# A change to a kernel

A Trainium2 kernel in raw Bass. Each change is traced through the code before it is run; then its result is given, and at the end why.

## The inputs

The reference program's inputs, by name, type and shape:

~~~text
x: float32 [8, 256, 256]
ctx_1024: float32 [8, 256, 256]
L0_xattn_Wq: float32 [256, 256]
L0_xattn_bq: float32 [256]
L0_xattn_Wk: float32 [256, 256]
L0_xattn_bk: float32 [256]
L0_xattn_Wv: float32 [256, 256]
L0_xattn_bv: float32 [256]
L0_xattn_Wo: float32 [256, 256]
L0_xattn_bo: float32 [256]
L0_ffn_router_w1: float32 [256, 128]
L0_ffn_router_w2: float32 [128, 16]
L0_ffn_w1: float32 [16, 256, 512]
L0_ffn_w2: float32 [16, 256, 512]
L0_ffn_w3: float32 [16, 512, 256]
L1_xattn_Wq: float32 [1024, 256]
L1_xattn_bq: float32 [1024]
L1_xattn_Wk: float32 [1024, 256]
L1_xattn_bk: float32 [1024]
L1_xattn_Wv: float32 [1024, 256]
L1_xattn_bv: float32 [1024]
L1_xattn_Wo: float32 [256, 1024]
L1_ffn_router_w: float32 [8, 256]
L1_ffn_w1: float32 [256, 3072]
L1_ffn_w2: float32 [3072, 256]
L2_ffn_ln_gamma: float32 [256]
L2_ffn_ln_beta: float32 [256]
L2_ffn_fc1_q: int32 [256, 1024]
L2_ffn_fc1_scales: float32 [2, 1024]
L2_ffn_fc1_bias: float32 [1024]
L2_ffn_fc2_q: int32 [1024, 256]
L2_ffn_fc2_scales: float32 [8, 256]
L2_ffn_fc2_bias: float32 [256]
L3_xattn_in_proj_weight: float32 [768, 256]
L3_xattn_in_proj_bias: float32 [768]
L3_xattn_out_proj_weight: float32 [256, 256]
L3_xattn_out_proj_bias: float32 [256]
L3_ffn_weight: float32 [256, 256]
L3_ffn_bias: float32 [256]
~~~

## The kernel

This version passes the check below. Parts that the changes do not touch are left out, as marked.

~~~python
from contextlib import ExitStack
import concourse.bass as bass
from concourse import mybir
P = 128
F32 = mybir.dt.float32
F32R = mybir.dt.float32r
I32 = mybir.dt.int32
U32 = mybir.dt.uint32
ALU = mybir.AluOpType
ACT = mybir.ActivationFunctionType
AX = mybir.AxisListType
B, S, D = 8, 256, 256
TILES = B * S // P
KC = D // P
TB = S // P
EPS = 1e-5
BANK = 512
def first(n):
    return isinstance(n, int) and n == 0
def after(engine, sem, n):
    if not (isinstance(n, int) and n <= 0):
        engine.wait_ge(sem, n)
class Chip:
    pass
def norm_stats(nc, dve, src, sem, buf, tile0, n, count, at=0):
    for j in range(n):
        last = nc.vector.bn_stats(buf.stats[:, at + j, :], src[:, tile0 + j, :])
    last.then_inc(sem["stats"], 1)
    dve.wait_ge(sem["stats"], count + 1)
    nc.vector.memset(buf.veps[:, at:at + n], EPS)
    for j in range(n):
        last = nc.vector.bn_aggr(buf.mv[:, at + j, :], buf.stats[:, at + j, :])
    last.then_inc(sem["aggr"], 1)
    dve.wait_ge(sem["aggr"], count + 1)
    nc.vector.tensor_tensor(buf.veps[:, at:at + n], buf.veps[:, at:at + n], buf.mv[:, at:at + n, 1], ALU.add).then_inc(sem["veps"], 1)
def norm_rstd(nc, pool, chip, sem, buf, n, count, at=0):
    pool.wait_ge(sem["veps"], count + 1)
    nc.gpsimd.tensor_tensor(buf.rstd[:, at:at + n], buf.veps[:, at:at + n], chip.minus_half[:, 0:n], ALU.pow).then_inc(sem["rstd"], 1)
def norm_apply(nc, dve, src, sem, buf, tile0, n, count, out, sem_out, at=0):
    dve.wait_ge(sem["rstd"], count + 1)
    for j in range(n):
        last = nc.vector.tensor_scalar(out[:, j, :], src[:, tile0 + j, :], buf.mv[:, at + j, 0:1], buf.rstd[:, at + j:at + j + 1],
                                       ALU.subtract, ALU.mult)
# ... lines 44 to 58 left out
def norm_buffers(nc, ctx, stage, n):
    buf = Bufs()
    buf.stats = ctx.enter_context(nc.sbuf_tensor(f"{stage}_stats", [P, n, 6], F32))
    buf.mv = ctx.enter_context(nc.sbuf_tensor(f"{stage}_mv", [P, n, 2], F32))
    buf.veps = ctx.enter_context(nc.sbuf_tensor(f"{stage}_veps", [P, n], F32))
    buf.rstd = ctx.enter_context(nc.sbuf_tensor(f"{stage}_rstd", [P, n], F32))
    return buf
def head_attention(nc, chip, stage, w, prefetch):
    H, HD = 16, 64
    SCALE = HD ** -0.5
    E = H * HD
    NCH = E // P
    HPC = P // HD
# ... lines 72 to 78 stand in the diff
    NV = TB * E // BANK
    STEP = {"hT": 6, ("k", 0): 7, ("q", 0): 8, ("k", 1): 10, ("q", 1): 11, ("v", 0): 12, ("k", 2): 13, ("v", 1): 14, ("q", 2): 15,
# ... lines 81 to 88 stand in the diff
    def unit(u):
        c, qt = divmod(u, TB)
        return c, (2 * c, 2 * c + 1), qt
    def rows(h):
        return (slice(0, HD), slice(HD, P)) if h % 2 == 0 else (slice(HD, P), slice(0, HD))
    COPIES = {"k": 6, "q": 4}
    def rounds_at(s, b, more, delay=0):
        if first(b):
            own = [name for name in rounds if name in FIRST_STEP and FIRST_STEP[name] + delay == s]
        else:
            own = [name for name in rounds if STEP[name] + delay == NU + s]
        return [(name, b) for name in own] + [(name, b + 1) for name in rounds if more and STEP[name] + delay == s]
    with ExitStack() as ctx:
        def sb(name, shape, dt=F32):
            return ctx.enter_context(nc.sbuf_tensor(f"{stage}_{name}", shape, dt))
        def pb(name, shape):
            return ctx.enter_context(nc.psum_tensor(f"{stage}_{name}", shape, F32))
        nb = norm_buffers(nc, ctx, stage, TB)
        hn = sb("hn", [P, TB, D])
        hT_hi, hT_lo = sb("hT_hi", [P, KC, S], F32R), sb("hT_lo", [P, KC, S], F32R)
        ctxT = sb("ctxT", [P, KC, S])
        ctx_hi, ctx_lo = sb("ctx_hi", [P, KC, S], F32R), sb("ctx_lo", [P, KC, S], F32R)
        k_hi = sb("k_hi", [P, H, S], F32R)
        k_lo = sb("k_lo", [P, H, S], F32R)
        q2 = sb("q2", [P, H, S], F32R)
        fresh = {what: [sb(f"{what}_fresh_{n}", [P, CPR, S], F32R) for n in ("hi", "lo")] for what in "kq"}
# ... lines 115 to 134 stand in the diff
        def placed(f, what, i):
            return sem[f"{what}_placed{i}"], 16 * COPIES[what] * (f + 1)
        def consumed(f, name):
            if name == "hT":
                return sem["hT_lo"], f + 1
            what, i = name
# ... lines 141 to 146 stand in the diff
            def context(f):
                if not first(f):
                    sp.wait_ge(sem["ctx_lo"], f)
                for kc in range(KC):
                    sp.dma_start(ctxT[:, kc, :], chip.ctxT_dram[kc * P:(kc + 1) * P, bass.ds(f * S, S)]).then_inc(sem["ctx"], 16)
# ... lines 152 to 156 left out
            def place(f, what, i):
                sp.wait_ge(sem[what + "_lo"], f * NCH + (i + 1) * CPR)
                hi, lo = fresh[what]
                for half in range(2):
# ... lines 161 to 163 left out
                    for to, at, part in copies:
                        sp.dma_start(to[at, heads, :].bitcast(F32), part[own, :, :].bitcast(F32)).then_inc(placed(f, what, i)[0], 16)
            def places(b, more, part=None):
                for s in range(NU):
                    for name, f in rounds_at(s, b, more, delay=1):
                        if name != "hT" and name[0] != "v":
                            place(f, *name)
                    if s == LAG + 2 and part is not None:
                        prefetch.part(sp, sem["wload"], part)
                    if s == CTX_STEP and b + 2 < B:
                        context(b + 2)
            sp.wait_ge(sem["zeros"], 1)
            for what in "kq":
                place(0, what, 0)
# ... lines 178 to 185 stand in the diff
            sp.wait_ge(sem["wload"], 16 * n)
        @block.tensor
        def _(pe):
            def claim(f, name):
                r = rounds.index(name)
                if r >= NPB:
                    pe.wait_ge(*consumed(f, rounds[r - NPB]))
                elif not first(f):
                    last_of_bank = rounds[r::NPB][-1]
                    pe.wait_ge(*consumed(f - 1, last_of_bank))
                    if r == OUT:
                        after(pe, sem["xadd"], f - 1)
                return ps_p[r % NPB]
            def front(f, name):
                if name == "hT":
                    pe.wait_ge(sem["hn"], f + 1)
                else:
                    if name == ("k", 0):
                        pe.wait_ge(sem["ctx_lo"], f + 1)
                    if name == ("q", 0):
                        pe.wait_ge(sem["hT_lo"], f + 1)
                    W, W_hi, W_lo = weights[name[0]]
# ... lines 208 to 213 left out
                elif name[0] == "v":
                    half, j = divmod(name[1], TB)
                    passes = [(c, wt, kc) for c, wt in ((ctx_hi, W_hi), (ctx_hi, W_lo), (ctx_lo, W_hi)) for kc in range(KC)]
# ... lines 217 to 219 left out
                else:
                    hi, lo = (ctx_hi, ctx_lo) if name[0] == "k" else (hT_hi, hT_lo)
                    passes = [(wt, x, kc) for wt, x in ((W_hi, hi), (W_hi, lo), (W_lo, hi)) for kc in range(KC)]
# ... lines 223 to 228 left out
            def scores(b, u):
                c, hh, qt = unit(u)
# ... lines 231 to 233 left out
                after(pe, sem["prob"], b * NU + u + 1 - NB)
                for i in range(2):
                    q = q2[:, hh[i], qt * P:(qt + 1) * P]
                    nc.tensor.matmul(ps_score[u % NB][:, i, :], q, k_hi[:, hh[i], :], start=True, stop=False)
                    last = nc.tensor.matmul(ps_score[u % NB][:, i, :], q, k_lo[:, hh[i], :], start=False, stop=True)
                last.then_inc(sem["score"], 1)
            def transposes(b, u):
                pe.wait_ge(sem["probn"], b * NU + u + 1)
                after(pe, sem["probT"], b * NU + u - 1)
                for i in range(2):
                    for kc in range(KC):
                        last = nc.tensor.transpose(ps_T[u % 2][:, kc, i, :], prob[:, u % NPROB, i, kc * P:(kc + 1) * P], chip.ident[:, :])
                last.then_inc(sem["T"], 1)
            def weighted_values(b, c):
# ... lines 248 to 269 stand in the diff
                    scores(b, s)
                    if s >= LAG:
                        transposes(b, s - LAG)
                    elif not first(b):
                        transposes(b - 1, NU + s - LAG)
                    if s == OUT_STEP and not first(b):
                        output(b - 1)
                    if s > LAG and (s - LAG) % TB == 0:
                        weighted_values(b, (s - LAG) // TB - 1)
                    elif s <= LAG and (NU + s - LAG) % TB == 0 and not first(b):
                        weighted_values(b - 1, (NU + s - LAG) // TB - 1)
# ... lines 281 to 284 left out
            pe.wait_ge(sem["zeros"], 1)
# ... lines 286 to 296 left out
        def _(dve):
            def context_low(f):
                dve.wait_ge(sem["ctx_hi"], f + 1)
                nc.vector.tensor_tensor(ctx_lo[:, :, :], ctxT[:, :, :], ctx_hi[:, :, :].bitcast(F32), ALU.subtract).then_inc(sem["ctx_lo"], 1)
            def hT_low(f):
                dve.wait_ge(sem["hT_hi"], f + 1)
                nc.vector.tensor_tensor(hT_lo[:, :, :], ps_p[0][:, :].rearrange("p (k s) -> p k s", k=KC), hT_hi[:, :, :].bitcast(F32),
                                        ALU.subtract).then_inc(sem["hT_lo"], 1)
            def low_part(what, f, c):
                if c % CPR == 0:
                    dve.wait_ge(sem[what + "_hi"], f * NCH + c + CPR)
                k, o = rounds.index((what, c // CPR)) % NPB, c % CPR
                (hi, lo), bias = fresh[what], (w.bk if what == "k" else w.bq)
                nc.vector.scalar_tensor_tensor(lo[:, o, :], ps_p[k][:, o * S:(o + 1) * S], bias[:, c:c + 1], hi[:, o, :].bitcast(F32),
                                               ALU.add, ALU.subtract).then_inc(sem[what + "_lo"], 1)
            def place_v(f, i):
# ... lines 313 to 319 stand in the diff
                elif name[0] == "v":
                    place_v(f, name[1])
                else:
                    for c in range(name[1] * CPR, (name[1] + 1) * CPR):
                        low_part(name[0], f, c)
            def largest(b, u):
                dve.wait_ge(sem["score"], b * NU + u + 1)
                nc.vector.tensor_reduce(nmax[:, u % NPROB, :], ps_score[u % NB][:, :, :], AX.X, ALU.max, negate=True).then_inc(sem["nmax"], 1)
            def normalise(b, u):
                dve.wait_ge(sem["prob"], b * NU + u + 1)
                nc.vector.reciprocal(rinv[:, u % NPROB, :], rsum[:, u % NPROB, :]).then_inc(sem["rinv"], 1)
                dve.wait_ge(sem["rinv"], b * NU + u + 1)
# ... lines 332 to 337 stand in the diff
                nc.vector.tensor_tensor(xt, xt, ps_p[OUT][:, :].rearrange("p (j d) -> p j d", j=TB), ALU.add).then_inc(sem["xadd"], 1)
            def batch(b, more):
                for s in range(NU):
                    largest(b, s)
                    for name, f in rounds_at(s, b, more, delay=1):
                        read_round(f, name)
                    if s >= 1:
# ... lines 345 to 350 stand in the diff
                                dve.wait_ge(back, 16)
                        norm_stats(nc, dve, chip.x, sem, nb, (b + 1) * TB, TB, b + 1)
                    if more and s == 2:
                        norm_apply(nc, dve, chip.x, sem, nb, (b + 1) * TB, TB, b + 1, hn, sem["hn"])
                    if s == OUT_STEP + 1 and not first(b):
# ... lines 356 to 359 left out
            norm_stats(nc, dve, chip.x, sem, nb, 0, TB, 0)
            norm_apply(nc, dve, chip.x, sem, nb, 0, TB, 0, hn, sem["hn"])
            context_low(0)
            for name in early:
                read_round(0, name)
            batch(0, True)
            with dve.Fori(1, B - 1) as b:
# ... lines 367 to 372 stand in the diff
            def context_high(f):
                act.wait_ge(sem["ctx"], 16 * KC * (f + 1))
                if not first(f):
                    act.wait_ge(*projected(f - 1, ("v", NV - 1)))
                nc.scalar.copy(ctx_hi[:, :, :], ctxT[:, :, :]).then_inc(sem["ctx_hi"], 1)
            def hT_high(f):
                act.wait_ge(*projected(f, "hT"))
                nc.scalar.copy(hT_hi[:, :, :], ps_p[0][:, :].rearrange("p (k s) -> p k s", k=KC)).then_inc(sem["hT_hi"], 1)
            def high_part(what, f, c):
                act.wait_ge(*projected(f, (what, c // CPR)))
                k, o = rounds.index((what, c // CPR)) % NPB, c % CPR
# ... lines 384 to 388 left out
                hi, bias = fresh[what][0], (w.bk if what == "k" else w.bq)
                nc.scalar.activation(hi[:, o, :], ps_p[k][:, o * S:(o + 1) * S], ACT.Identity, bias=bias[:, c:c + 1]).then_inc(sem[what + "_hi"], 1)
# ... lines 391 to 396 left out
            def exponentials(b, u):
                act.wait_ge(sem["nmax"], b * NU + u + 1)
                for i in range(2):
                    last = nc.scalar.activation(prob[:, u % NPROB, i, :], ps_score[u % NB][:, i, :], ACT.Exp,
                                                bias=nmax[:, u % NPROB, i:i + 1], accum_out=rsum[:, u % NPROB, i:i + 1])
                last.then_inc(sem["prob"], 1)
            def keep_probT(b, u):
                c, hh, qt = unit(u)
                act.wait_ge(sem["T"], b * NU + u + 1)
                if qt == 0:
                    after(act, sem["pv"], b * NCH + c - 1)
# ... lines 408 to 414 stand in the diff
                        read_round(f, name)
                    if s >= LAG:
                        keep_probT(b, s - LAG)
                    elif not first(b):
                        keep_probT(b - 1, NU + s - LAG)
                    exponentials(b, s)
                    if s > LAG and (s - LAG) % TB == 0:
                        keep_output(b, (s - LAG) // TB - 1)
                    elif s <= LAG and (NU + s - LAG) % TB == 0 and not first(b):
                        keep_output(b - 1, (NU + s - LAG) // TB - 1)
# ... lines 425 to 430 left out
            last.then_inc(sem["zeros"], 1)
# ... lines 432 to 435 left out
            with act.Fori(1, B - 1) as b:
                batch(b, True)
            batch(B - 1, False)
            for u in range(NU - LAG, NU + 1):
                if u < NU:
                    keep_probT(B - 1, u)
                if u % TB == 0:
                    keep_output(B - 1, u // TB - 1)
        @block.gpsimd
# ... lines 445 to 451 stand in the diff
    SCALE = HD ** -0.5
    E = H * HD
    NCH = E // P
    NPAIR = H // 2
    NT = B * NPAIR
    PPU = 4
# ... lines 458 to 463 left out
    NPT = 4
    NO = 4
    NV = 3
    NPROJ = 3
    LAG = 7
    HALF = 64
    K1, K2 = 3 * HD, 3 * HD + 2
    STRIP = 2 * HD
# ... lines 472 to 499 left out
    with ExitStack() as ctx:
        def sb(name, shape, dt=F32):
            return ctx.enter_context(nc.sbuf_tensor(f"{stage}_{name}", shape, dt))
        def pb(name, shape):
            return ctx.enter_context(nc.psum_tensor(f"{stage}_{name}", shape, F32))
        nb = norm_buffers(nc, ctx, stage, TB)
        hn = sb("hn", [P, TB, D])
        hT_hi, hT_lo = sb("hT_hi", [P, KC, S], F32R), sb("hT_lo", [P, KC, S], F32R)
        ctxT = sb("ctxT", [P, KC, S])
        ctx_hi, ctx_lo = sb("ctx_hi", [P, KC, S], F32R), sb("ctx_lo", [P, KC, S], F32R)
        W_hi = [sb(f"W{kind}_hi", [P, KC, E], F32R) for kind in "qkv"]
        weights = {kind: (W, hi, lo) for kind, W, hi, lo in zip("qkv", (w.WqT, w.WkT, w.WvT), W_hi, (w.Wq_lo, w.Wk_lo, w.Wv_lo))}
        k_hi, k_lo, q_hi, q_lo = (sb(n, [P, NCH, S], F32R) for n in ("k_hi", "k_lo", "q_hi", "q_lo"))
        qa, ka = (sb(n, [P, RING, PPU, S], F32R) for n in ("qa", "ka"))
        vb = sb("vb", [P, NV, TB, H, STRIP])
        probT = sb("probT", [P, NPT, 2, KC, S])
        osb = sb("osb", [P, NO, S])
        on = sb("on", [P, 2, TB, P])
        oT = sb("oT", [P, NCH, TB, P])
        nmax = sb("nmax", [P, 2, TB, 2 * PPU])
        m_hi, m_lo = (sb(n, [2 * PPU, 2, S], F32R) for n in ("m_hi", "m_lo"))
        rinv = sb("rinv", [P, 2, 2 * TB * PPU])
# ... lines 522 to 527 left out
        ps_o = pb("o", [P, S])
        ps_proj = [pb(f"proj{i}", [P, BANK]) for i in range(NPROJ)]
        sem = stage_semaphores(nc, chip, stage,
                               "stats aggr veps rstd hn ones bq W_hi W_lo ctx ctx_hi ctx_lo xbias wload late x_next x_rest "
                               "hTp qp kp vp mTp OTp BTp outp hT_hi hT_lo q_hi q_lo k_hi k_lo vb m_hi m_lo rinv on oT xadd "
                               "score nmax st exp pv osb qrow0 qrow1 qrow2 qrow3 krow0 krow1 krow2 krow3 mrow0 mrow1"
                               + (" l_stats l_aggr l_veps l_rstd l_hn amax qscale iscale v grid unit low big t_ up upp step rows_ "
                                  "XTp linp kept l_xbias l_xadd stored" if linear else ""))
# ... lines 536 to 549 left out
                after(sp, sem["ctx_lo"], f)
                for kc in range(KC):
                    sp.dma_start(ctxT[:, kc, :], chip.ctxT_dram[kc * P:(kc + 1) * P, f * S:(f + 1) * S]).then_inc(sem["ctx"], 16)
# ... lines 553 to 584 left out
        def _(pe):
            def project(kind, n):
# ... lines 587 to 591 left out
                    pe.wait_ge(sem["hn"], n + 1)
# ... lines 593 to 595 left out
                elif kind in "qkv":
# ... lines 597 to 600 left out
                        pe.wait_ge(sem["hT_lo"], n + 1)
                    else:
                        pe.wait_ge(sem["ctx_lo"], n + 1)
                    h_hi, h_lo = (hT_hi, hT_lo) if kind == "q" else (ctx_hi, ctx_lo)
                    for o in range(2):
                        if kind == "v":
                            passes = [(h[:, kc, o * P:(o + 1) * P], W[:, kc, :]) for h, W, kc in three(h_hi, h_lo, hi, lo)]
                        else:
                            passes = [(W[:, kc, o * P:(o + 1) * P], h[:, kc, :]) for W, h, kc in three(hi, lo, h_hi, h_lo)]
# ... lines 610 to 612 left out
                    pe.wait_ge(sem["nmax"], 2 * PPU * (n + 1))
# ... lines 614 to 637 left out
                        pe.wait_ge(sem["late"], 16 * len(late))
                    pe.wait_ge(sem["oT"], NCH * (n + 1))
# ... lines 640 to 643 left out
            def scores_and_shifted(T, t, i):
# ... lines 645 to 652 left out
                        pe.wait_ge(sem["nmax"], 2 * (T - 1) + i + 1)
# ... lines 654 to 659 left out
                for half in range(2):
                    if now:
                        rows = slice(i * HALF, i * HALF + K1)
                        last_s = nc.tensor.matmul(ps_s[i][:, half, :], qa[rows, u % RING, j, half * P:(half + 1) * P], ka[rows, u % RING, j, :],
                                                  start=True, stop=True)
                    if behind:
                        rows = slice(o * HALF, o * HALF + K2)
# ... lines 667 to 669 left out
                    last_s.then_inc(sem["score"], 1)
# ... lines 671 to 675 left out
                    pe.wait_ge(sem["vb"], f + 1)
# ... lines 677 to 682 left out
                last.then_inc(sem["pv"], 1)
# ... lines 684 to 692 left out
        def _(dve):
            def weights_low(kind):
                W, hi, lo = weights[kind]
                dve.wait_ge(sem["W_hi"], "kqv".index(kind) + 1)
# ... lines 697 to 702 left out
                dve.wait_ge(sem["hT_hi"], f + 1)
                nc.vector.tensor_tensor(hT_lo[:, :, :], bank("hT", f)[:, :].rearrange("p (k s) -> p k s", k=KC),
                                        hT_hi[:, :, :].bitcast(F32), ALU.subtract).then_inc(sem["hT_lo"], 1)
            def low_part(kind, f):
                lo, hi, bias = (k_lo, k_hi, w.bk) if kind == "k" else (q_lo, q_hi, w.bq)
# ... lines 708 to 723 left out
                nc.vector.reciprocal(rinv[:, u % 2, :], heads[:, :, HD]).then_inc(sem["rinv"], 1)
                after(dve, sem["BTp"], u - 1)
                dve.wait_ge(sem["rinv"], u + 1)
# ... lines 727 to 732 left out
                dve.wait_ge(sem["score"], 2 * t + i + 1)
                nc.vector.tensor_reduce(nmax[:, u % 2, :, i * PPU + j], ps_s[i][:, :, :], AX.X, ALU.max, negate=True).then_inc(sem["nmax"], 1)
# ... lines 735 to 762 left out
                    dve.wait_ge(sem["xadd"], i)
# ... lines 764 to 769 left out
                        dve.wait_ge(sem["wload"], 32)
# ... lines 771 to 823 left out
                            dve.wait_ge(sem["x_rest"], 16)
                        norm_stats(nc, dve, chip.x, sem, nb, f * TB, TB, f)
                    if T == 8 * f + APPLY:
                        after(dve, sem["hTp"], f)
                        norm_apply(nc, dve, chip.x, sem, nb, f * TB, TB, f, hn, sem["hn"])
# ... lines 829 to 834 left out
        def _(act):
# ... lines 836 to 838 left out
                    nc.scalar.activation(hi[:, :, :], W, ACT.Copy, scale=SCALE).then_inc(sem["W_hi"], 1)
                else:
                    nc.scalar.copy(hi[:, :, :], W).then_inc(sem["W_hi"], 1)
            def context_high(f):
                act.wait_ge(sem["ctx"], 16 * KC * (f + 1))
                after(act, sem["vp"], f)
                nc.scalar.copy(ctx_hi[:, :, :], ctxT[:, :, :]).then_inc(sem["ctx_hi"], 1)
            def hT_high(f):
                act.wait_ge(sem["hTp"], f + 1)
                after(act, sem["qp"], f)
                nc.scalar.copy(hT_hi[:, :, :], bank("hT", f)[:, :].rearrange("p (k s) -> p k s", k=KC)).then_inc(sem["hT_hi"], 1)
            def high_part(kind, f):
                hi, bias = (k_hi, w.bk) if kind == "k" else (q_hi, w.bq)
# ... lines 852 to 864 left out
                after(act, sem["pv"], GPB * (f - NV + 1))
# ... lines 866 to 871 left out
            def place_maxima(u, t):
                part, name = (m_hi, "m_hi") if t == 0 else (m_lo, "m_lo")
# ... lines 874 to 880 left out
            def keep_oT(u):
                b, c = divmod(u, UPB)
                if u == 0 and late:
                    act.wait_ge(sem["late"], 16 * len(late))
                act.wait_ge(sem["BTp"], u + 1)
                after(act, sem["outp"], b)
                nc.scalar.activation(oT[:, c, :, :], bank("BT", u)[:, 0:S].rearrange("p (q s) -> p q s", q=TB), ACT.Identity,
                                     bias=w.bv[:, c:c + 1]).then_inc(sem["oT"], 1)
            def keep_output(n):
                act.wait_ge(sem["pv"], n + 1)
# ... lines 891 to 894 left out
                after(act, sem["pv"], (t - NPT) // PPG + 1)
# ... lines 896 to 916 left out
                act.dma_start(dst, src).then_inc(sem["late"], 16)
            for dst, src in x_rest[1:]:
                act.dma_start(dst, src).then_inc(sem["x_rest"], 16)
# ... lines 920 to 944 left out
                    loads = prefetch(act, sem["wload"])
            act.wait_ge(sem["wload"], 16 * loads)
# ... lines 947 to 952 left out
                        pool.wait_ge(sem["late"], 16 * len(late))
                    pool.wait_ge(sem["hn"], b + 1)
# ... lines 955 to 958 left out
                pool.wait_ge(sem["ctx_hi"], f + 1)
                nc.gpsimd.tensor_tensor(ctx_lo[:, :, :], ctxT[:, :, :], ctx_hi[:, :, :].bitcast(F32), ALU.subtract).then_inc(sem["ctx_lo"], 1)
# ... lines 961 to 1002 left out
def expert_choice_ffn(nc, chip, stage, w, prefetch, heads):
    E, CAP, FF = 16, 64, 512
    RH = 128
    NF = FF // P
    SLOTS = B * CAP // P
# ... lines 1008 to 1011 left out
    with ExitStack() as ctx:
        def sb(name, shape, dt=F32):
            return ctx.enter_context(nc.sbuf_tensor(f"{stage}_{name}", shape, dt))
        def pb(name, shape):
            return ctx.enter_context(nc.psum_tensor(f"{stage}_{name}", shape, F32))
        nb = norm_buffers(nc, ctx, stage, TILES)
        hn = sb("hn", [P, TILES, D])
        hT = sb("hT", [P, KC, B * S])
        routerT = sb("routerT", [P, B * S])
        prob = sb("prob", [P, S])
        nmax = sb("nmax", [P, 1])
        rsum = sb("rsum", [P, 1])
        rinv = sb("rinv", [P, 1])
# ... lines 1025 to 1033 left out
        rows = hn[:, 0:2 * SLOTS, :].rearrange("p (q s) d -> p q s d", q=2)
# ... lines 1035 to 1040 left out
        W_hi = [w.high, sb("W_hi", [P, 3 * KC * FF], F32R)[:, :]]
# ... lines 1042 to 1047 left out
        sem = stage_semaphores(nc, chip, stage,
                   "stats aggr veps rstd hn hTp hT hidden routerT logit top next nmax exp slotp slot "
                   "saved heads_hi heads_lo rows_due gathered0 gathered1 rowsTp rowsT up gate y y_hi y_lo rowsT_lo W_hi W_lo down weighted added wload raw")
# ... lines 1051 to 1161 left out
        def _(dve):
# ... lines 1163 to 1226 left out
            def heads_low():
                for n, what in enumerate("kqv"):
                    W, W_hi, W_lo = heads[what]
# ... lines 1230 to 1263 left out
        def _(act):
# ... lines 1265 to 1279 left out
            def high(e, f):
# ... lines 1281 to 1293 left out
            def heads_high():
                act.wait_ge(sem["wload"], heads["loads"])
                for what in "kqv":
                    W, W_hi, W_lo = heads[what]
# ... lines 1298 to 1367 left out
def context_attention(nc, chip, stage, prefetch, w, q):
    with ExitStack() as ctx:
        def sb(name, shape, dt=F32):
            return ctx.enter_context(nc.sbuf_tensor(f"{stage}_{name}", shape, dt))
        def pb(name, shape):
            return ctx.enter_context(nc.psum_tensor(f"{stage}_{name}", shape, F32))
        nb = norm_buffers(nc, ctx, stage, TB)
# ... lines 1375 to 1378 left out
        prob = sb("prob", [P, TB, S])
        probT = sb("probT", [P, KC, TB, P])
        nmax = sb("nmax", [P, TB])
        rsum = sb("rsum", [P, TB])
        rinv = sb("rinv", [P, TB])
# ... lines 1384 to 1386 left out
        ps_o = pb("o", [P, TB, D])
# ... lines 1388 to 1454 left out
        def _(dve):
# ... lines 1456 to 1463 left out
            def stats(f):
# ... lines 1465 to 1552 left out
def quantised_front(nc, chip, ctx, stage, w):
# ... lines 1554 to 1556 left out
    def sb(name, shape, dt=F32):
        return ctx.enter_context(nc.sbuf_tensor(f"{stage}_{name}", shape, dt))
    def pb(name, shape):
        return ctx.enter_context(nc.psum_tensor(f"{stage}_{name}", shape, F32))
# ... lines 1561 to 1615 left out
def quantised_ffn(nc, chip, stage, w, prefetch, q):
    F = 1024
    NF = F // P
    with ExitStack() as ctx:
        def sb(name, shape, dt=F32):
            return ctx.enter_context(nc.sbuf_tensor(f"{stage}_{name}", shape, dt))
        def pb(name, shape):
            return ctx.enter_context(nc.psum_tensor(f"{stage}_{name}", shape, F32))
        na, h, hT_hi, hT_lo, sa, sem = q.na, q.h, q.hT_hi, q.hT_lo, q.sa, q.sem
# ... lines 1625 to 1628 left out
        W_hi, W_lo = q.W_hi, q.W_lo
# ... lines 1630 to 1718 left out
        def _(pool):
# ... lines 1720 to 1725 left out
                xt = chip.x[:, bass.ds(g * GT, GT), :]
                nc.gpsimd.tensor_tensor(xt, xt, h[:, :, :], ALU.add).then_inc(sem["xres"], 1)
            residual(0)
            with pool.Fori(1, GROUPS) as g:
# ... lines 1730 to 1736 stand in the diff
    NFT = FF // P
    NCH = sum(WIDTHS) // P
    NP = 2 * TILES
    NT = NP + E - 1
    NROW, NZ, NQ = 6, 4, 2
    PIECES = 12
# ... lines 1743 to 1745 left out
    with ExitStack() as ctx:
        def sb(name, shape, dt=F32):
            return ctx.enter_context(nc.sbuf_tensor(f"{stage}_{name}", shape, dt))
        def pb(name, shape):
            return ctx.enter_context(nc.psum_tensor(f"{stage}_{name}", shape, F32))
        stats = sb("stats", [P, TILES, 6])
        mv = sb("mv", [P, TILES, 2])
        veps = sb("veps", [P, TILES])
        rstd = sb("rstd", [P, TILES])
# ... lines 1755 to 1759 left out
        score = sb("score", [P, TILES, E])
# ... lines 1761 to 1765 left out
        both = sb("both", [P, TILES, E])
# ... lines 1767 to 1777 left out
        col = sb("col", [P, NP, P], F32R)
        tile_of = sb("tile_of", [P, NP, 2, NT], F32R)
        owned = sb("owned", [P, NT])
        pair = sb("pair", [P, NT])
# ... lines 1782 to 1788 left out
        rows = hn[:, 0:NROW, :]
# ... lines 1790 to 1795 left out
        ps_T = [pb(f"T{i}", [P, GN]) for i in range(2)]
        ps_u = [pb(f"u{i}", [P, FF]) for i in range(2)]
        ps_y = [pb(f"y{i}", [P, NFT, P]) for i in range(2)]
        ps_z = [pb(f"z{i}", [P, BANK]) for i in range(2)]
# ... lines 1800 to 1806 stand in the diff
        W1_hi, W1_lo = w.W1_hi, w.W1_lo
        W2_lo = w.W2_lo.rearrange("p f d -> p (f d)")
        c_col, c_tri = route[:, 0:P], route[:, P:2 * P]
# ... lines 1810 to 1814 left out
        def piece(n):
            if n < PIECES // 2:
                cols = slice(n * BANK, (n + 1) * BANK)
                return w.W1[:, :, cols], W1_hi[:, :, cols], W1_lo[:, :, cols]
            c = (n - PIECES // 2) * 4
            return w.W2[:, c:c + 4, :], W2_hi[:, c * D:(c + 4) * D].rearrange("p (f d) -> p f d", d=D), w.W2_lo[:, c:c + 4, :]
        block = ctx.enter_context(nc.Block())
# ... lines 1822 to 1827 stand in the diff
                sp.wait_ge(sem["hn"], g + 1)
                for i in range(2):
                    half = chip.pair_rows[i * B * S:(i + 1) * B * S, :].rearrange("(t p) d -> p t d", p=P)
                    sp.dma_start(half[:, g * GT:(g + 1) * GT, :], hn[:, g * GT:(g + 1) * GT, :]).then_inc(sem["saved"], 16)
        @block.tensor
        def _(pe):
            def transpose_h(g):
                pe.wait_ge(sem["hn"], g + 1)
                for kc in range(KC):
# ... lines 1837 to 1839 left out
                    last.then_inc(sem["hTp"], 1)
# ... lines 1841 to 1854 left out
            def rank():
# ... lines 1856 to 2065 left out
        def _(act):
            def keep_hT(g):
                after(act, sem["routed"], g - 1)
                for kc in range(KC if g < GROUPS - 1 else 1):
                    act.wait_ge(sem["hTp"], g * KC + kc + 1)
# ... lines 2071 to 2076 stand in the diff
                nc.scalar.copy(rowsT_hi[:, t % NQ, :, :], ps_T[t % 2][:, 0:D].rearrange("p (k s) -> p k s", k=KC)).then_inc(sem["rowsT"], 1)
            def rectify(t):
                act.wait_ge(sem["up"], t + 1)
                after(act, sem["sq"], t - 1)
                nc.scalar.activation(relu[:, t % NQ, 0:2 * P], ps_u[t % 2][:, 0:2 * P], ACT.Relu)
                nc.scalar.activation(relu[:, t % NQ, 2 * P:], ps_u[t % 2][:, 2 * P:], ACT.Relu, scale=wide[:, t:t + 1]).then_inc(sem["relu"], 1)
            def high(t):
                act.wait_ge(sem["yTp"], t + 1)
                nc.scalar.copy(y_hi[:, t % NQ, :, :], ps_y[t % 2][:, :, :]).then_inc(sem["y_hi"], 1)
            def keep_z(t):
                act.wait_ge(sem["down"], t + 1)
                after(act, scattered[t % NZ], 16 * (t // NZ))
                nc.scalar.copy(z[:, t % NZ, :], ps_z[t % 2][:, 0:D]).then_inc(sem["z"], 1)
            nc.scalar.activation(inv[:, :], chip.minus_half[:, :], ACT.Sigmoid)
            def keep_scoreT(g):
                act.wait_ge(sem["routed"], g + 1)
# ... lines 2093 to 2118 left out
        def _(pool):
# ... lines 2120 to 2149 left out
            pool.wait_ge(sem["saved"], 16 * (1 + 2 * GROUPS))
            pool.wait_ge(sem["rows"], 1)
            for t in range(NROW):
                gather(t)
            pool.wait_ge(sem["rows"], 2)
# ... lines 2155 to 2160 left out
def load_heads(a, prefix, E, at, parts, high=None):
    w = Weights()
    n = E // P
    w.WqT = at[:, 0:KC * E].rearrange("p (k e) -> p k e", k=KC)
    w.WkT = at[:, KC * E:2 * KC * E].rearrange("p (k e) -> p k e", k=KC)
# ... lines 2166 to 2172 stand in the diff
    narrow = E == D
    if narrow:
        w.bv = at[:, 0:n]
    three = lambda area: (area[:, i * KC * E:(i + 1) * KC * E].rearrange("p (k e) -> p k e", k=KC) for i in range(3))
# ... lines 2177 to 2184 stand in the diff
        dmas = [(w.WqT, rows("WqT")), (w.WkT, rows("WkT")), (w.WvT, rows("WvT")), (w.bq, a[prefix + "bq"]), (w.bk, a[prefix + "bk"])]
        if late:
            dmas += w.late
# ... lines 2188 to 2191 left out
def load_quantised(a, at, parts):
# ... lines 2193 to 2204 left out
    prefetch = Weights()
# ... lines 2206 to 2210 left out
def load_choice(a, at, parts):
    w = Weights()
    FF = 512
    words = 3 * KC * FF
# ... lines 2215 to 2227 left out
def load_top2(a, at, parts, high):
# ... lines 2229 to 2233 left out
    w.W1_lo = parts[:, 0:KC * NF * P].rearrange("p (k f) -> p k f", k=KC)
    w.W2_lo = parts[:, KC * NF * P:KC * NF * P + NF * D].rearrange("p (f d) -> p f d", d=D)
# ... lines 2236 to 2239 left out
            sp.dma_start(dst, src).then_inc(sem, 16)
        return len(dmas)
    prefetch = Weights()
    prefetch.behind = lambda sp, sem: fetch(sp, sem, [(w.W1, a["L1_W1"].rearrange("(k p) f -> p k f", p=P))])
# ... lines 2244 to 2249 stand in the diff
    return w, prefetch
def load_block_quantised(a, at):
    w = Weights()
    w.W = at[:, 0:TB * D].rearrange("p (o d) -> p o d", d=D)
    w.bias = at[:, TB * D:TB * D + D]
    w.work = at[:, 1024:1024 + 9 * TB * D].rearrange("p (n j d) -> p n j d", n=9, j=TB)
    def fetch(sp, sem):
        sp.dma_start(w.W, a["L3_W"].rearrange("(o p) d -> p o d", p=P)).then_inc(sem, 16)
        sp.dma_start(w.bias, a["L3_bias"].partition_broadcast(P)).then_inc(sem, 16)
        return 2
    return w, fetch
def build(nc, a, out):
    with ExitStack() as ctx:
        def sb(name, shape, dt=F32):
            return ctx.enter_context(nc.sbuf_tensor(name, shape, dt))
# ... lines 2265 to 2297 left out
        w3, fetch3 = load_top2(a, area_odd, odd_parts, even_parts)
# ... lines 2299 to 2304 left out
        with ExitStack() as st:
            sem = stage_semaphores(nc, chip, "start", "load weights consts")
            block = st.enter_context(nc.Block())
            @block.sync
            def _(sp):
                sp.dma_start(chip.x[:, 0:TB, :], x_tiles[:, 0:TB, :]).then_inc(sem["load"], 16)
                sp.dma_start(chip.ident[:, :], a["ident"]).then_inc(sem["load"], 16)
                fetch0(sp, sem["weights"], late=False)
                sp.wait_ge(sem["load"], 32)
            @block.gpsimd
            def _(pool):
                nc.gpsimd.memset(chip.minus_half[:, :], -0.5).then_inc(sem["consts"], 1)
                pool.wait_ge(sem["consts"], 1)
        stages = [lambda: narrow_head_attention(nc, chip, "a0", w0, fetch1, w0.late, [(chip.x[:, TB:2 * TB, :], x_tiles[:, TB:2 * TB, :]),
                                                                                               (chip.x[:, 2 * TB:, :], x_tiles[:, 2 * TB:, :])]),
                  lambda: expert_choice_ffn(nc, chip, "f1", w1, fetch2, {"k": (w2.WkT, w2.Wk_hi, w2.Wk_lo), "q": (w2.WqT, w2.Wq_hi, w2.Wq_lo),
# ... lines 2321 to 2327 stand in the diff
        with ExitStack() as shared:
            fronts = []
            def front5():
# ... lines 2331 to 2338 left out
def arrays_of(i):
# ... lines 2340 to 2342 left out
    a = {"x": f["x"].reshape(B * S, D), "ctxT": c(f["ctx_1024"].reshape(B * S, D).T), "ctx": f["ctx_1024"].reshape(B * S, D), "ident": np.eye(P, dtype=np.float32)}
    def heads(prefix, Wq, Wk, Wv, Wo, bq, bk, bv, bo):
        E = Wq.shape[0]
        hd = E // 16
        if hd == 16:
# ... lines 2348 to 2354 stand in the diff
        a[prefix + "bv"] = bv
        if bo is not None:
            a[prefix + "bo"] = bo
    g = lambda n: f["L0_xattn_" + n]
    heads("L0_", g("Wq"), g("Wk"), g("Wv"), g("Wo"), g("bq"), g("bk"), g("bv"), g("bo"))
    g = lambda n: f["L1_xattn_" + n]
    heads("L1_", g("Wq"), g("Wk"), g("Wv"), g("Wo"), g("bq"), g("bk"), g("bv"), None)
# ... lines 2362 to 2393 left out
~~~

## The check

Each version is built for the chip and then run in the instruction-level simulator with its race detector on. The run must end, and the outputs must be finite and agree with the reference within bounds. A version can fail by a data race, a semaphore race, a deadlock, NaN or inf, wrong values, a read of memory that it has not written, or a refusal by the build. The simulator fills memory that was never written with NaN and refuses most reads of bytes that still belong to an earlier tile. The race detector takes semaphore waits and drains, with what follows from them, as order. Queue order serves between TensorE's matmuls and transposes, except in the row-tile case below; on another engine it does not order a compute instruction's write after an earlier compute instruction's read, whatever the distance. It also counts as data races, when nothing orders them, two engines on one PSUM bank and 32-partition quadrant, reads included; two matmuls from different row tiles of one tiling mode into one bank and quadrant; and two Pool instructions in which different Q7 cores both read or both write the same 16 partitions, the cores being counted from each operand's start partition. A wait on an engine's compute instruction covers its earlier compute instructions. Most reads of SBUF or PSUM bytes last written under another tensor's name are refused, padding included.

## Change 1, to the kernel above

~~~diff
--- before.py
+++ after.py
@@ -72,7 +72,7 @@
     NU = NCH * TB
     NB = 2
     NPROB = 4
-    NPB = 3
+    NPB = 2
     LAG = 3
     CPR = BANK // S
     NKQ = NCH // CPR
@@ -81,8 +81,8 @@
             ("k", 3): NU + 1, ("q", 3): NU + 2, ("v", 2): NU + LAG, ("v", 3): NU + LAG + 1}
     rounds = list(STEP)
     early = ["hT", ("k", 0), ("q", 0)]
-    FIRST_STEP = {("k", 1): 0, ("q", 1): 0, ("v", 0): 1, ("k", 2): 1, ("v", 1): 2, ("q", 2): 2, ("k", 3): 3, ("q", 3): 3, ("v", 2): 3, ("v", 3): 4}
-    OUT_STEP = LAG + 1
+    FIRST_STEP = {("k", 1): 0, ("q", 1): 0, ("v", 0): 1, ("k", 2): 1, ("v", 1): 2, ("q", 2): 2, ("k", 3): 3, ("q", 3): 3, ("v", 2): 4, ("v", 3): 4}
+    OUT_STEP = LAG + 2
     CTX_STEP = LAG + 3
     OUT = len(rounds) % NPB
     PER = [len(rounds[k::NPB]) for k in range(NPB)]
@@ -115,20 +115,21 @@
         vb = sb("vb", [P, TB, E])
         prob = sb("prob", [P, NPROB, 2, S])
         probT = sb("probT", [P, 2, KC, 2, S])
-        oT = sb("oT", [P, NCH, TB, P])
+        oT_hi = sb("oT_hi", [P, NCH, TB, P], F32R)
+        oT_lo_late = sb("oT_lo", [P, NCH - w.oT_early, TB, P], F32R)
         nmax = sb("nmax", [P, NPROB, 2])
         rsum = sb("rsum", [P, NPROB, 2])
         rinv = sb("rinv", [P, NPROB, 2])
         ps_score = [pb(f"score{i}", [P, 2, S]) for i in range(NB)]
         ps_T = [pb(f"T{i}", [P, KC, 2, P]) for i in range(2)]
-        ps_o = pb("o", [P, S])
+        ps_o = [pb(f"o{i}", [P, S]) for i in range(2)]
         ps_p = [pb(f"proj{i}", [P, BANK]) for i in range(NPB)]
         sem = stage_semaphores(nc, chip, stage,
-                   "stats aggr veps rstd hn zeros proj0 proj1 proj2 out ctx ctx_hi ctx_lo hT_hi hT_lo k_hi k_lo "
-                   "q_hi q_lo vb score nmax prob rinv probn T probT pv oT xadd wload x x_rest "
+                   "stats aggr veps rstd hn zeros proj0 proj1 out ctx ctx_hi ctx_lo hT_hi hT_lo k_hi k_lo "
+                   "q_hi q_lo vb score nmax prob rinv probn T probT pv oT oT_lo Wo_hi Wo_lo xadd wload x x_rest "
                    "k_placed0 k_placed1 k_placed2 k_placed3 q_placed0 q_placed1 q_placed2 q_placed3")
         weights = {"k": (w.WkT, w.Wk_hi, w.Wk_lo), "q": (w.WqT, w.Wq_hi, w.Wq_lo), "v": (w.WvT, w.Wv_hi, w.Wv_lo)}
-        proj = (sem["proj0"], sem["proj1"], sem["proj2"])
+        proj = (sem["proj0"], sem["proj1"])
         def projected(f, name):
             r = rounds.index(name)
             return proj[r % NPB], f * PER[r % NPB] + r // NPB + 1
@@ -141,6 +142,8 @@
             if what == "v":
                 return sem["vb"], f * NV + i + 1
             return sem[what + "_lo"], f * NCH + (i + 1) * CPR
+        def oT_lo(c):
+            return w.oT_lo[c] if c < w.oT_early else oT_lo_late[:, c - w.oT_early, :, :]
         block = ctx.enter_context(nc.Block())
         @block.sync
         def _(sp):
@@ -178,8 +181,8 @@
             places(0, True)
             n = prefetch.beside(sp, sem["wload"])
             for b in range(1, B - 1):
-                places(b, True, b - 1)
-                n += 1
+                places(b, True, b - 1 if b - 1 < prefetch.early_parts else None)
+            n += prefetch.early_parts
             places(B - 1, False)
             sp.wait_ge(sem["vb"], B * NV)
             n += prefetch.behind(sp, sem["wload"])
@@ -248,22 +251,26 @@
                 if c % (NCH // 2) == 0:
                     pe.wait_ge(sem["vb"], b * NV + (1 if c == 0 else 2) * TB)
                 pe.wait_ge(sem["probT"], b * NU + TB * (c + 1))
-                after(pe, sem["oT"], b * NCH + c)
+                after(pe, sem["oT_lo"], b * NCH + c - 1)
                 for kc in range(KC):
                     for i in range(2):
                         at = (2 * c + i) * HD
-                        last = nc.tensor.matmul(ps_o[i * HD:(i + 1) * HD, :], vb[:, kc, at:at + HD], probT[:, c % 2, kc, i, :],
+                        last = nc.tensor.matmul(ps_o[c % 2][i * HD:(i + 1) * HD, :], vb[:, kc, at:at + HD], probT[:, c % 2, kc, i, :],
                                                 start=(kc == 0), stop=(kc == KC - 1))
                 last.then_inc(sem["pv"], 1)
             def output(b):
-                pe.wait_ge(sem["oT"], (b + 1) * NCH)
+                pe.wait_ge(sem["oT_lo"], (b + 1) * NCH)
+                if first(b):
+                    pe.wait_ge(sem["Wo_lo"], 1)
                 held = rounds[OUT::NPB][-1]
                 pe.wait_ge(*consumed(b + 1 if not isinstance(b, int) or b < B - 1 else b, held))
                 after(pe, sem["xadd"], b)
                 for qt in range(TB):
                     for c in range(NCH):
-                        last = nc.tensor.matmul(ps_p[OUT][:, qt * D:(qt + 1) * D], oT[:, c, qt, :], w.WoT[:, c, :],
-                                                start=(c == 0), stop=(c == NCH - 1))
+                        passes = (oT_hi[:, c, qt, :], w.Wo_hi), (oT_hi[:, c, qt, :], w.Wo_lo), (oT_lo(c)[:, qt, :], w.Wo_hi)
+                        for n, (o, wt) in enumerate(passes):
+                            last = nc.tensor.matmul(ps_p[OUT][:, qt * D:(qt + 1) * D], o, wt[:, c, :],
+                                                    start=(c == 0 and n == 0), stop=(c == NCH - 1 and n == len(passes) - 1))
                 last.then_inc(sem["out"], 1)
             def batch(b, more):
                 for s in range(NU):
@@ -313,7 +320,7 @@
                 dve.wait_ge(*projected(f, ("v", i)))
                 k, (half, j) = rounds.index(("v", i)) % NPB, divmod(i, TB)
                 at = slice(half * BANK, (half + 1) * BANK)
-                nc.vector.tensor_tensor(vb[:, j, at], ps_p[k][:, :], w.bv[:, at], ALU.add).then_inc(sem["vb"], 1)
+                nc.vector.tensor_copy(vb[:, j, at], ps_p[k][:, :]).then_inc(sem["vb"], 1)
             def read_round(f, name):
                 if name == "hT":
                     hT_low(f)
@@ -332,6 +339,10 @@
                 for i in range(2):
                     last = nc.vector.tensor_scalar(prob[:, u % NPROB, i, :], prob[:, u % NPROB, i, :], rinv[:, u % NPROB, i:i + 1], None, ALU.mult)
                 last.then_inc(sem["probn"], 1)
+            def low_output(b, c):
+                dve.wait_ge(sem["oT"], b * NCH + c + 1)
+                nc.vector.scalar_tensor_tensor(oT_lo(c), ps_o[c % 2][:, :].rearrange("p (q s) -> p q s", q=TB), w.bv[:, c:c + 1], oT_hi[:, c, :, :].bitcast(F32),
+                                               ALU.add, ALU.subtract).then_inc(sem["oT_lo"], 1)
             def add(b):
                 dve.wait_ge(sem["out"], b + 1)
                 xt = chip.x[:, bass.ds(b * TB, TB), :]
@@ -345,6 +356,10 @@
                         normalise(b, s - 1)
                     elif not first(b):
                         normalise(b - 1, NU - 1)
+                    if s > LAG + 1 and (s - 1 - LAG) % TB == 0:
+                        low_output(b, (s - 1 - LAG) // TB - 1)
+                    elif s <= LAG + 1 and (NU + s - 1 - LAG) % TB == 0 and not first(b):
+                        low_output(b - 1, (NU + s - 1 - LAG) // TB - 1)
                     if more and s == 0:
                         if first(b):
                             for back in chip.x_back[1:]:
@@ -367,6 +382,9 @@
                 batch(b, True)
             batch(B - 1, False)
             normalise(B - 1, NU - 1)
+            for s in range(NU, NU + LAG + 2):
+                if (s - 1 - LAG) % TB == 0:
+                    low_output(B - 1, (s - 1 - LAG) // TB - 1)
             add(B - 1)
         @block.scalar
         def _(act):
@@ -408,7 +426,8 @@
                 nc.scalar.copy(probT[:, c % 2, :, :, qt * P:(qt + 1) * P], ps_T[u % 2][:, :, :, :]).then_inc(sem["probT"], 1)
             def keep_output(b, c):
                 act.wait_ge(sem["pv"], b * NCH + c + 1)
-                nc.scalar.copy(oT[:, c, :, :], ps_o[:, :].rearrange("p (q s) -> p q s", q=TB)).then_inc(sem["oT"], 1)
+                nc.scalar.activation(oT_hi[:, c, :, :], ps_o[c % 2][:, :].rearrange("p (q s) -> p q s", q=TB), ACT.Identity,
+                                     bias=w.bv[:, c:c + 1]).then_inc(sem["oT"], 1)
             def batch(b, more):
                 for s in range(NU):
                     for name, f in rounds_at(s, b, more, delay=1):
@@ -445,7 +464,11 @@
         def _(pool):
             chip.sems.clear_last_stage(nc)
             norm_rstd(nc, pool, chip, sem, nb, TB, 0)
-            with pool.Fori(1, B) as f:
+            nc.gpsimd.tensor_copy(w.Wo_hi, w.WoT).then_inc(sem["Wo_hi"], 1)
+            norm_rstd(nc, pool, chip, sem, nb, TB, 1)
+            pool.wait_ge(sem["Wo_hi"], 1)
+            nc.gpsimd.tensor_tensor(w.Wo_lo, w.WoT, w.Wo_hi.bitcast(F32), ALU.subtract).then_inc(sem["Wo_lo"], 1)
+            with pool.Fori(2, B) as f:
                 norm_rstd(nc, pool, chip, sem, nb, TB, f)
 def narrow_head_attention(nc, chip, stage, w, prefetch, late=(), x_rest=(), linear=None, out=None):
     H, HD = 16, 16
@@ -1730,7 +1753,7 @@
                 norm_rstd(nc, pool, chip, sa, na, GT, g)
                 norm_rstd(nc, pool, chip, sem, q.nb, GT, g)
                 residual(g)
-def top2_experts(nc, chip, stage, w):
+def top2_experts(nc, chip, stage, w, prefetch):
     WIDTHS = [256] * 4 + [512] * 4
     E = len(WIDTHS)
     FF = max(WIDTHS)
@@ -1800,7 +1823,7 @@
         ps_rank, ps_total = (ps_z[1][:, k * P:(k + 1) * P].rearrange("p (t e) -> p t e", e=E) for k in range(2))
         ps_pair = ps_y[0][:, :, :].rearrange("p f s -> p (f s)")[:, 0:2 * NT].rearrange("p (k t) -> p k t", k=2)
         sem = stage_semaphores(nc, chip, stage,
-                   "consts cleared stats aggr veps rstd hn saved hTp hT routed score top both rank W_hi W_lo_pool W_lo_dve col pair rows table "
+                   "consts late cleared stats aggr veps rstd hn saved hTp hT routed score top both rank W_hi W_lo_pool W_lo_dve col pair rows table "
                    "gathered0 gathered1 gathered2 gathered3 gathered4 gathered5 hT_last scoreT scorep rowsTp rowsT rowsT_lo up relu sq yTp y_hi y_lo down z")
         gathered = [sem[f"gathered{k}"] for k in range(NROW)]
         scattered = chip.scattered
@@ -1822,6 +1845,8 @@
         @block.sync
         def _(sp):
             sp.dma_start(route[:, :], chip.route_dram).then_inc(sem["consts"], 16)
+            for part in prefetch.late_parts:
+                prefetch.part(sp, sem["late"], part)
             sp.wait_ge(sem["cleared"], 1)
             sp.dma_start(chip.pair_rows[PAIRS:PAIRS + P, :], z[:, 0, :]).then_inc(sem["saved"], 16)
             for g in range(GROUPS):
@@ -2071,6 +2096,8 @@
                     nc.scalar.copy(hT[:, g % 2, kc, :], ps_T[kc][:, :]).then_inc(sem["hT"], 1)
             def high_weights(n):
                 raw, hi, lo = piece(n)
+                if n == PIECES - len(prefetch.late_parts):
+                    act.wait_ge(sem["late"], 16 * len(prefetch.late_parts))
                 nc.scalar.copy(hi, raw).then_inc(sem["W_hi"], 1)
             def keep_rows(t):
                 act.wait_ge(sem["rowsTp"], t + 1)
@@ -2166,7 +2193,7 @@
     w.WvT = at[:, 2 * KC * E:3 * KC * E].rearrange("p (k e) -> p k e", k=KC)
     w.WoT = at[:, 3 * KC * E:3 * KC * E + n * D].rearrange("p (c d) -> p c d", c=n)
     at = at[:, 3 * KC * E + n * D:]
-    w.bv = at[:, 0:E]
+    w.bv = at[:, E + 2 * n:E + 3 * n]
     w.bq = at[:, E:E + n]
     w.bk = at[:, E + n:E + 2 * n]
     w.bo = at[:, E + 32:E + 32 + D] if prefix + "bo" in a else None
@@ -2177,8 +2204,13 @@
     w.Wq_lo, w.Wk_lo, w.Wv_lo = three(parts)
     if not narrow:
         w.Wq_hi, w.Wk_hi, w.Wv_hi = three(high)
+        chunks = lambda words: words.rearrange("p (c d) -> p c d", c=n)
+        w.Wo_lo, w.Wo_hi = chunks(parts[:, 3 * KC * E:3 * KC * E + n * D]), chunks(high[:, 5 * KC * E:5 * KC * E + n * D])
+        bare = parts[:, 3 * KC * E + n * D:]
+        w.oT_lo = [bare[:, i:i + D].rearrange("p (q s) -> p q s", q=TB) for i in (*range(0, E, D), E + 32)]
+        w.oT_early = len(w.oT_lo)
     rows = lambda name: a[prefix + name].rearrange("(k p) e -> p k e", p=P)
-    w.late = [(w.WoT, rows("WoT")), (w.bv, a[prefix + "bv"] if narrow else a[prefix + "bv"].partition_broadcast(P))]
+    w.late = [(w.WoT, rows("WoT")), (w.bv, a[prefix + "bv"])]
     if w.bo is not None:
         w.late.append((w.bo, a[prefix + "bo"].partition_broadcast(P)))
     def fetch(sp, sem, late=True):
@@ -2244,6 +2276,8 @@
     W2 = a["L1_W2"].rearrange("(f p) d -> p f d", p=P)
     each = NF // (B - 2)
     prefetch.part = lambda sp, sem, i: fetch(sp, sem, [(w.W2[:, i * each:(i + 1) * each, :], W2[:, i * each:(i + 1) * each, :])])
+    prefetch.early_parts = 4
+    prefetch.late_parts = range(4, B - 2)
     prefetch.beside = lambda sp, sem: fetch(sp, sem, [
         (w.router, a["L1_router"].rearrange("(k p) e -> p k e", p=P)),
         (w.countdown, a["countdown"].partition_broadcast(P))])
@@ -2321,7 +2355,7 @@
                                                                          "v": (w2.WvT, w2.Wv_hi, w2.Wv_lo), "bq": w2.bq, "scale": 64 ** -0.5,
                                                                          "loads": 16 * (5 + len(w2.late))}),
                   lambda: head_attention(nc, chip, "a2", w2, fetch3),
-                  lambda: top2_experts(nc, chip, "f3", w3),
+                  lambda: top2_experts(nc, chip, "f3", w3, fetch3),
                   lambda: context_attention(nc, chip, "a4", prefetch5, w5, front5()),
                   lambda: quantised_ffn(nc, chip, "f5", w5, fetch6, front5()),
                   lambda: narrow_head_attention(nc, chip, "a6", w6, fetch7, linear=w7, out=out)]
@@ -2348,7 +2382,7 @@
             chunk, half, d, pair = np.meshgrid(np.arange(E // P), np.arange(2), np.arange(hd), np.arange(4), indexing="ij")
             order = ((2 * (4 * chunk + pair) + half) * hd + d).reshape(-1)
             Wq, bq, Wk, bk = Wq[order], bq[order], Wk[order], bk[order]
-            bv = c(bv.reshape(-1, P).T)
+        bv = c(bv.reshape(-1, P).T)
         for n, m in (("WqT", Wq), ("WkT", Wk), ("WvT", Wv), ("WoT", Wo)):
             a[prefix + n] = c(m.T)
         a[prefix + "bq"], a[prefix + "bk"] = c(bq.reshape(-1, P).T), c(bk.reshape(-1, P).T)
~~~

### Trace

1. Inventory, in diff order.
 - `NPB` 3→2; `FIRST_STEP[("v",2)]` 3→4; `OUT_STEP` `LAG+1`→`LAG+2`. `OUT` and `PER` follow.
 - Buffers: `oT` becomes `oT_hi` (F32R) plus `oT_lo_late`; `ps_o` becomes two [P,256] tensors; `proj2` goes; `oT_lo`, `Wo_hi`, `Wo_lo` semaphores arrive.
 - `oT_lo(c)` picks `w.oT_lo[c]` or the late buffer.
 - SP: W2 parts 0 to 3 only.
 - PE: `weighted_values` alternates banks and waits on `oT_lo`; `output` takes three passes.
 - DVE: `place_v` drops the bias; `low_output` is new, also in the epilogue. ACT: `keep_output` adds the bias.
 - Pool: `Wo_hi`, `Wo_lo`; the loop starts at 2.
 - `top2_experts`: `late` semaphore, late DMAs, one ACT wait.
 - Loads: `w.bv` becomes [P,8] at E+2n; `Wo_lo`, `Wo_hi`, `w.oT_lo` are views; host `bv` is reshaped for both widths.

2. Constants. NCH=8, NU=16, CPR=2, NV=4, 13 rounds. `OUT` = 13%2 = 1, `PER` = [7,6]. Bank 0 holds hT,q0,q1,k2,q2,q3,v3; bank 1 holds k0,k1,v0,v1,k3,v2. `projected` gives `f*PER + r//2 + 1`, the place of each round in its bank. In `hT_low`, `ps_p[0]` is still right, since r=0.

3. Does a two-bank ring deadlock? The old hunk ends with `for s in range(NU):` at line 269 and `scores(b, s)` is line 270, so scores open a step; the `front` call falls in left-out lines 281 to 284, after `weighted_values`. DVE reads a round one step later, after `largest(b, s)`. A round therefore needs its step at least one after that of round r-2. Steady steps 6,7,8,10,11,12,13,14,15,17,18,19,20 give gaps of at least 2. In batch 0: v0(1) after k1(0), k2(1) after q1(0), v1(2) after v0(1), q2(2) after k2(1), k3(3) after v1(2), q3(3) after q2(2), v2(4) after k3(3), v3(4) after q3(3). The old value 3 for v2 would have met k3 in the same step; the 4 closes that. Early q0 waits for `hT_lo` 1, which DVE reaches before k0's read.

4. Bank 1 and the output. `output(b-1)` runs at step 5 of batch b. `held` is v2 and `consumed(b, v2)` is `vb` >= 4b+3, reached on DVE at step 4. The next user, k0(b+1) at step 7, waits `consumed(b, v2)` and `xadd` >= b; `add(b-1)` is DVE step 6, after score 6, already issued. hT(b+1) at step 6 needs v3(b), read at DVE step 5. No cycle.

5. `low_output` trips. For s=6,8,10,12,14 c is 0..4; next batch s=0,2,4 give 5,6,7. The epilogue `range(16, 21)` gives 16→5, 18→6, 20→7. Eight per batch, in order. PE's weighted c is at step 2c+5 and `keep_output` c at ACT step 2c+5, so DVE step 2c+6 waits only on earlier work. `weighted_values(b,c)` waits `oT_lo` >= 8b+c-1, which is chunk c-2, the last user of `ps_o[c % 2]`; 8b is even, so parity holds across batches. Since `low_output` waits `oT`, the same wait covers ACT's read. For (7,7) the wait is 62, met by chunk (7,5) in the epilogue.

6. Could `keep_output(b,0)` overwrite `oT_hi` while `output(b-1)` reads it? At step 5, `output(b - 1)` is written before `weighted_values(b, 0)`. ACT waits on that `pv`, and the check's rule covers earlier PE instructions. DVE's write of `oT_lo(0)` follows `oT`. Ordered.

7. Is `vb` still guarded? `place_v` v0(b+1) waits on its projection at step 12, after weighted (b,3) at step 11. v2(b+1) is projected at step 3, after weighted (b,7) of the same step. Chunk 4 waits `vb` >= 4b+4, from reads at steps 4 and 5, long before step 13.

8. Do the two `ps_o` tensors share a bank? Each is 1 KiB. PE's weighted (c+1) at step 2c+7 does not wait for `low_output(c)`, so a shared bank would collide. The Trainium skill makes any two engines on one bank and quadrant an error. Before the change `ps_o` was followed by 512-word `proj` tensors, which must begin on a bank boundary for their 512-column matmuls; the narrow stage has the same layout. Giving each tensor its own bank makes 2+2+2+2=8 banks, and the old layout 2+2+1+3=8. This is consistent, though it does not show how two half-bank tensors are placed. The point stays the main uncertainty.

9. Does `output(0)` wait for `Wo_lo`? `if first(b)` is false for a loop register, and PE's loop lines are left out. If it is a register, the wait is never issued. Another path: `output(0)` waits `oT_lo` >= 8, made by DVE at batch 1 step 4. DVE's `norm_apply` at batch 1 step 2 waits `rstd` >= 3, made by Pool in the first trip of `Fori(2, B)`, after `Wo_lo`. The wait covers earlier Pool instructions. Ordered either way. Pool does 2+6=8 norms.

10. `Wo_lo` on Pool waits `Wo_hi` >= 1, so its read of the other result is ordered. All operands are SBUF. If `Wo_lo` lies over `WoT`, it is the same elements in place. `WoT` is among the loads counted in stage f1.

11. Views. `Wo_lo` is `parts[6144:8192]`, `Wo_hi` is `high[10240:12288]`. W2 parts are 4 chunks, 1024 words each; parts 4 and 5 in a layout W1 then W2 are exactly 10240..12288. This explains late fetching: early parts 0..3 stop at 10240. `bare` offsets 0,256,512,768,1056 skip 1024..1055, where bq, bk and bv (1040..1048) lie if `parts` aliases `at`. Every `oT_lo` word is written by `low_output` before `output`. The last view ends at word 9504; the width of the area is left out.

12. Bias. Chunk c holds channels c*128+p, and `bv.reshape(-1, P).T` gives [p,c]. Probabilities are normalised before `vb` is applied, so adding bv afterwards is equal. `low_output` computes (ps+bv)-hi. Narrow keeps `at[:, 0:n]`. The three products drop only lo times lo. Start only at c=0,n=0: the second qt's clear comes after the first qt's group is complete.

13. f3. SP issues parts 4 and 5 with 16 each. ACT waits 32 at n = 12-2 = 10, and piece 10 starts at chunk (10-6)*4=16, the first late chunk. The lines of the low parts are left out; their waits cannot be read. In a2, n = 2+4+1 loads matches the DMAs issued.

14. Space: `oT_lo_late` adds 3 KiB; the total cannot be formed from printed lines. `low_output` takes one PSUM tensor and one SBUF tensor, legal on VectorE.

15. Weighing. No fault follows from the printed lines. The riskiest new access is PE writing one `ps_o` beside DVE reading the other; reuse of the same one is closed by `after(pe, sem["oT_lo"], b * NCH + c - 1)`. What remains is bank placement, which would be a data race, and then the unseen area width or SBUF total. The forecast is a pass.

Verdict before the run: it passes the check (chance of passing: 80 in 100).

### Result

The version passed the check. It also gave the right result on a Trainium2 chip.

## Why change 1 passed

A near version failed with a data race:

~~~text
PsumBankConflict: PSUM bank conflict (core 0): DVE READ(a2_o) and the earlier PE WRITE(a2_o) both use PSUM bank 4, partitions 0-31, and nothing orders them: the earlier instruction is PE instruction #3149 and engine DVE is only synchronized with PE instructions through #3130.
Prior Instruction I-6582 :  PE Matmult out=[dt.float32@a2_o_set+256:[[512, 64], [1, 256]]] in=[dt.float32@a2_probT_set+1536:[[2048, 128], [1, 256]], dt.float32@a2_vb_set+1152:[[2048, 128], [1, 64]]] start_tensor_calc=False stop_tensor_calc=True tile_size=(128, 64) tile_position=(0, 0) 
[cut]
~~~

From that version to this one (the hunks that bear on the fault; one other is left out):

~~~diff
--- before.py
+++ after.py
@@ -73,5 +73,5 @@
     NB = 2
     NPROB = 4
-    NPB = 3
+    NPB = 2
     LAG = 3
     CPR = BANK // S
@@ -123,12 +123,12 @@
         ps_score = [pb(f"score{i}", [P, 2, S]) for i in range(NB)]
         ps_T = [pb(f"T{i}", [P, KC, 2, P]) for i in range(2)]
-        ps_o = pb("o", [P, 2, S])
+        ps_o = [pb(f"o{i}", [P, S]) for i in range(2)]
         ps_p = [pb(f"proj{i}", [P, BANK]) for i in range(NPB)]
         sem = stage_semaphores(nc, chip, stage,
-                   "stats aggr veps rstd hn zeros proj0 proj1 proj2 out ctx ctx_hi ctx_lo hT_hi hT_lo k_hi k_lo "
+                   "stats aggr veps rstd hn zeros proj0 proj1 out ctx ctx_hi ctx_lo hT_hi hT_lo k_hi k_lo "
                    "q_hi q_lo vb score nmax prob rinv probn T probT pv oT oT_lo Wo_hi Wo_lo xadd wload x x_rest "
                    "k_placed0 k_placed1 k_placed2 k_placed3 q_placed0 q_placed1 q_placed2 q_placed3")
         weights = {"k": (w.WkT, w.Wk_hi, w.Wk_lo), "q": (w.WqT, w.Wq_hi, w.Wq_lo), "v": (w.WvT, w.Wv_hi, w.Wv_lo)}
-        proj = (sem["proj0"], sem["proj1"], sem["proj2"])
+        proj = (sem["proj0"], sem["proj1"])
         def projected(f, name):
             r = rounds.index(name)
@@ -256,5 +256,5 @@
                     for i in range(2):
                         at = (2 * c + i) * HD
-                        last = nc.tensor.matmul(ps_o[i * HD:(i + 1) * HD, c % 2, :], vb[:, kc, at:at + HD], probT[:, c % 2, kc, i, :],
+                        last = nc.tensor.matmul(ps_o[c % 2][i * HD:(i + 1) * HD, :], vb[:, kc, at:at + HD], probT[:, c % 2, kc, i, :],
                                                 start=(kc == 0), stop=(kc == KC - 1))
                 last.then_inc(sem["pv"], 1)
@@ -342,5 +342,5 @@
             def low_output(b, c):
                 dve.wait_ge(sem["oT"], b * NCH + c + 1)
-                nc.vector.scalar_tensor_tensor(oT_lo(c), ps_o[:, c % 2, :].rearrange("p (q s) -> p q s", q=TB), w.bv[:, c:c + 1], oT_hi[:, c, :, :].bitcast(F32),
+                nc.vector.scalar_tensor_tensor(oT_lo(c), ps_o[c % 2][:, :].rearrange("p (q s) -> p q s", q=TB), w.bv[:, c:c + 1], oT_hi[:, c, :, :].bitcast(F32),
                                                ALU.add, ALU.subtract).then_inc(sem["oT_lo"], 1)
             def add(b):
@@ -427,5 +427,5 @@
             def keep_output(b, c):
                 act.wait_ge(sem["pv"], b * NCH + c + 1)
-                nc.scalar.activation(oT_hi[:, c, :, :], ps_o[:, c % 2, :].rearrange("p (q s) -> p q s", q=TB), ACT.Identity,
+                nc.scalar.activation(oT_hi[:, c, :, :], ps_o[c % 2][:, :].rearrange("p (q s) -> p q s", q=TB), ACT.Identity,
                                      bias=w.bv[:, c:c + 1]).then_inc(sem["oT"], 1)
             def batch(b, more):
~~~

The easiest place to break is the PV accumulator, because `low_output` adds a late VectorE reader. The only wait of `weighted_values` on those reads is `oT_lo` at `b * NCH + c - 1` for chunk c, so chunk c+1 can be written while chunk c is still being read. `ps_o = [pb(f"o{i}", [P, S]) for i in range(2)]` keeps this right: the two chunks use different tensors, and the wait covers reuse of either one.

In the near version both halves were one tensor, `pb("o", [P, 2, S])`, of 2 KiB per partition. The message names a PE write at `a2_o_set+256`. Its operands `a2_vb_set+1152` and `a2_probT_set+1536` decode to c=1, kc=1, i=0. It collides with a DVE read in bank 4, likely `low_output(0, 0)`. For c=1 in batch 0 the wait is `oT_lo` >= 0, which is dropped.

The columns are disjoint, but the rule goes by bank and 32-partition quadrant; the PSUM page of the Trainium skill and the check both state it. `NPB = 2` gives up one projection bank: 2 score, 2 transpose, 2 output and 2 projection banks make 8. That the two `ps_o` tensors occupy separate banks is inferred from the pass, since no printed line places them.

The trace in hindsight. The forecast was right. Step 8 decided it: it found that chunk c+1 does not wait for `low_output(c)`, and that only separate banks make this safe. Steps 3 to 5 closed the two-bank ring and the reuse of each `ps_o`. The checker's pass settles, for this build, the doubts over bank placement (step 8), area width (step 11), the unseen waits of the low parts (step 13) and SBUF space (step 14). Step 8's placement was an inference. Steps 3 and 7 rested on left-out lines for the place of `front`, step 9 for PE's loop, and steps 10 and 11 for aliasing of the areas.

To carry over. When a second engine starts reading a double-buffered PSUM accumulator late, check that the wait before the other buffer's write covers that read, or that the buffers lie in different banks; disjoint columns of one bank do not suffice.
